# A change to a kernel

A Trainium2 kernel in raw Bass. Each change is traced through the code before it is run; then its result is given, and at the end why.

## The inputs

From the reference program:

~~~python
kernel_name = 'mk_decoder_preln_d1_seqx_r4_3ad1a2'
~~~

The reference program's inputs, by name, type and shape:

~~~text
x: float32 [4, 1024, 256]
ctx_1024: float32 [4, 77, 256]
mask_BxSxS2_ik1: int32 [4, 1024, 77]
L0_attn_Wq: float32 [256, 256]
L0_attn_bq: float32 [256]
L0_attn_Wk: float32 [256, 64]
L0_attn_bk: float32 [64]
L0_attn_Wv: float32 [256, 64]
L0_attn_bv: float32 [64]
L0_attn_Wo: float32 [256, 256]
L0_attn_bo: float32 [256]
L0_xattn_Wq: float32 [16, 256, 64]
L0_xattn_Wk: float32 [16, 256, 64]
L0_xattn_Wv: float32 [16, 256, 64]
L0_xattn_Wo: float32 [1024, 256]
L0_ffn_ln_scale: float32 [256]
L0_ffn_ln_bias: float32 [256]
L0_ffn_gate_w: float32 [8, 256]
L0_ffn_Wg: float32 [8, 256, 512]
L0_ffn_Wu: float32 [8, 256, 512]
L0_ffn_Wd: float32 [8, 512, 256]
L0_ffn_sWg: float32 [256, 512]
L0_ffn_sWu: float32 [256, 512]
L0_ffn_sWd: float32 [512, 256]
~~~

## The kernel

This version passes the check below. Parts that the changes do not touch are left out, as marked.

~~~python
import math
import concourse.bass as bass
from concourse import mybir
from contextlib import ExitStack
F32 = mybir.dt.float32
F32R = mybir.dt.float32r
BF16 = mybir.dt.bfloat16
I32 = mybir.dt.int32
U32 = mybir.dt.uint32
ALU = mybir.AluOpType
ACT = mybir.ActivationFunctionType
AX = mybir.AxisListType
P = 128
D = 256
KD = D // P
B = 4
S = 1024
TB = S // P
NT = B * TB
# ... lines 20 to 28 left out
NE = 8
TOP = 2
NTM = TOP * B * S // P + NE - 1
NSLOT = NTM * P
# ... lines 33 to 36 left out
HALF = 512
# ... lines 38 to 44 left out
def at(i, per, plus):
    return i * per + plus
def peeled(i, below):
    return isinstance(i, int) and i < below
# ... lines 49 to 74 left out
def phase_qkv(nc, T):
    X, ident, VA, q_parts, k_parts = T["X"], T["ident"], T["VA"], T["q_parts"], T["k_parts"]
    with ExitStack() as ctx:
        def sb(name, shape, dt=F32):
            return ctx.enter_context(nc.sbuf_tensor(name, shape, dt))
        def sem(name):
            return ctx.enter_context(nc.semaphore(name))
# ... lines 82 to 94 left out
        psT = ctx.enter_context(nc.psum_tensor("psT", [P, 2, HALF], F32))
# ... lines 96 to 114 left out
        stored = T["q_stored"]
# ... lines 116 to 121 left out
        def _(sp):
# ... lines 123 to 128 left out
            for i in range(NQ):
                e, b = i % 2, i // (S // HALF)
                tokens = slice(i % (S // HALF) * HALF, (i % (S // HALF) + 1) * HALF)
                for n, (m, rows) in enumerate(MS):
# ... lines 133 to 137 left out
                    sp.dma_start(to.rearrange("j r n -> r j n"), part.bitcast(F32)[0:rows, e, :, m, :]).then_inc(stored[e], 16)
# ... lines 139 to 159 left out
        def _(dve):
            def step(quad):
                def take_low(n):
                    if t := quad(2):
# ... lines 164 to 169 left out
                        dve.scalar_tensor_tensor(part[0:rows, e, 1, m, :], psQ[0:rows, m, :], bqk[0:rows, m:m + 1],
                                                 part.bitcast(F32)[0:rows, e, 0, m, :], ALU.add, ALU.subtract).then_inc(low_done, 1)
                if t := quad(0):
# ... lines 173 to 185 left out
                    dve.tensor_scalar(var_eps[:, e, :], mean_var[:, e, :, 1], LN_EPS, None, ALU.add).then_inc(veps_done, 1)
                take_low(0)
                take_low(1)
                if t := quad(0):
# ... lines 190 to 193 left out
                    for q in range(QUAD):
                        dve.tensor_scalar(xn[:, e, q, :], X[:, i * QUAD + q, :], mean_var[:, e, q, 0:1], rstd[:, e, q:q + 1],
                                          ALU.subtract, ALU.mult).then_inc(xn_done, 1)
                take_low(2)
                if t := quad(2):
                    i, e = t
                    dve.wait_ge(v_done, at(i, 1, 1))
                    dve.tensor_copy(VA[:, :, :, :].rearrange("p (g b) t v -> p b g t v", b=B)[:, i // (S // HALF), :, bass.ds(i % (S // HALF) * QUAD, QUAD), 0:HD],
# ... lines 202 to 204 left out
        def _(act):
# ... lines 206 to 211 left out
            act.activation(VA[:, :, :, :].rearrange("p g t v -> p (g t v)"), ident[:, 0:1].to_broadcast([P, NG * TB * VW]),
                           ACT.Copy, scale=0.0).then_inc(va_set, 1)
            act.wait_ge(va_set, 1)
            act.activation(VA[:, :, :, HD:HD + 1].rearrange("p g t v -> p (g t) v"),
                           ident[:, 0:1].rearrange("p (a v) -> p a v", a=1).to_broadcast([P, NG * TB, 1]),
                           ACT.Copy, bias=1.0, scale=0.0).then_inc(va_set, 1)
            act.wait_ge(w_loaded, 16 * 5)
            def step(quad):
                def turned(q):
                    if t := quad(1):
# ... lines 222 to 225 left out
                        act.activation(xnT[:, e, :, q * P:(q + 1) * P],
                                       psT[:, q % 2, 0:KD * P].rearrange("p (k n) -> p k n", k=KD), ACT.Copy).then_inc(xnT_done, 1)
                def part1(n):
                    if t := quad(2):
# ... lines 230 to 232 left out
                        if n == 0 and not peeled(i, 2):
                            act.wait_ge(stored[e], (i - e) // 2 * NSTORE)
# ... lines 235 to 293 left out
def phase_attention(nc, T):
    VA, OU, QS, KS, m_parts = T["VA"], T["OU"], T["QS"], T["KS"], T["m_parts"]
    loaded = T["loaded"]
    with ExitStack() as ctx:
        def sb(name, shape, dt=F32):
            return ctx.enter_context(nc.sbuf_tensor(name, shape, dt))
        def sem(name):
            return ctx.enter_context(nc.semaphore(name))
# ... lines 302 to 365 left out
        def _(pool):
            pool.memset(zero[:, :, :], 0.0).then_inc(zero_set, 1)
            pool.wait_ge(zero_set, 1)
            for rows in (T["xf_rows"], T["acc"]):
# ... lines 370 to 375 left out
            def maxima(g):
# ... lines 377 to 383 left out
                pool.tensor_tensor(max_parts[:, 1, :], neg_max[:, :], max_parts[:, 0, :], ALU.subtract).then_inc(m2_done, 1)
# ... lines 385 to 418 left out
        def _(act):
            def take_out(i, half):
                act.wait_ge(pv_done, count(i, NC, TB * (half + 1)))
                act.activation(OU[:, :, :].rearrange("p g (b n) -> p (g b) n", b=B)[:, i, half * HALF:(half + 1) * HALF], psO[:, 0, :],
                               ACT.Copy).then_inc(out_copied, 1)
# ... lines 424 to 503 left out
EARLY_TILES = 24
# ... lines 505 to 528 left out
def phase_self_out(nc, T):
    X, ident = T["X"], T["ident"]
    with ExitStack() as ctx:
        def sb(name, shape, dt=F32):
            return ctx.enter_context(nc.sbuf_tensor(name, shape, dt))
        def sem(name):
            return ctx.enter_context(nc.semaphore(name))
# ... lines 536 to 542 left out
        psU = ctx.enter_context(nc.psum_tensor("psU", [P, 2, HALF], F32))
        psY = ctx.enter_context(nc.psum_tensor("psY", [P, 2, HALF], F32))
# ... lines 545 to 550 left out
        y_done = sem("so_y_done")
# ... lines 552 to 561 left out
        def _(pool):
            pool.wait_ge(w_in, 32)
            with pool.Fori(0, NT) as i:
                pool.tensor_tensor(X[:, i, :], X[:, i, :], bo[:, :], ALU.add).then_inc(bias_added, 1)
                pool.wait_ge(bias_added, at(i, 1, 1))
        @block.tensor
        def _(pe):
            pe.wait_ge(w_in, 32)
            def step(tile):
                if t := tile(2):
# ... lines 572 to 575 left out
                    for k in range(KD):
                        mm = pe.matmul(psY[:, e, 0:D], ONT[:, e, k, :], wo[:, k, :], start=(k == 0), stop=(k == KD - 1))
                    mm.then_inc(y_done, 1)
# ... lines 579 to 597 left out
        def _(dve):
            def step(tile):
# ... lines 600 to 611 left out
                if t := tile(2):
                    i, e = t
                    dve.wait_ge(y_done, at(i, 1, 1))
                    dve.wait_ge(bias_added, at(i, 1, 1))
                    dve.tensor_tensor(X[:, i, :], psY[:, e, 0:D], X[:, i, :], ALU.add).then_inc(x_added, 1)
            staggered(dve, NT, (0, 1, 2), step)
        @block.scalar
        def _(act):
            def copy(i, e):
                act.wait_ge(turned, at(i, 1, 1))
                if not peeled(i, 2):
                    act.wait_ge(y_done, at(i, 1, -1))
                act.activation(ONT[:, e, :, :], psU[:, e, 0:D].rearrange("p (k n) -> p k n", k=KD), ACT.Copy).then_inc(turned_in, 1)
# ... lines 625 to 650 left out
def phase_context(nc, T):
    ident, VO, mx_kept, mx_in = T["ident"], T["VO"], T["mx_kept"], T["mx_in"]
    KX, cx, cxT, wk, wq, wv, wo, VX, VT = (T[f"cx_{n}"] for n in ("keys", "rows", "turned", "wk", "wq", "wv", "wo", "values", "products"))
    with ExitStack() as ctx:
        def sem(name):
            return ctx.enter_context(nc.semaphore(name))
# ... lines 657 to 759 left out
        def _(dve):
            def low(u):
                r, k = divmod(u, KD)
                dve.wait_ge(high_in, u + 1)
                dve.tensor_tensor(pair_columns(MA[:, :, 1, k, :], r), pair_banks(u), pair_columns(MA[:, :, 0, k, :], r),
                                  ALU.subtract).then_inc(low_in, 1)
            def norm_first():
# ... lines 767 to 771 left out
                for i in range(NORMED):
                    dve.wait_ge(T["x_mv_done"], i + 1)
                    dve.tensor_scalar(T["x_var_eps"][:, i:i + 1], T["x_mean_var"][:, i, 1:2], LN_EPS, None, ALU.add).then_inc(T["x_veps_done"], 1)
                for i in range(NORMED):
                    dve.wait_ge(T["x_rstd_done"], i + 1)
                    dve.tensor_scalar(T["x_xn"][:, i, :], T["X"][:, i, :], T["x_mean_var"][:, i, 0:1], T["x_rstd"][:, i:i + 1],
                                      ALU.subtract, ALU.mult).then_inc(T["x_xn_done"], 1)
# ... lines 779 to 794 left out
        def _(act):
            act.wait_ge(turned, 1)
            act.activation(cxT[:, :, :], psP[:, :, 0:CX], ACT.Copy).then_inc(turned_in, 1)
            for r in range(NPR):
                act.wait_ge(k_done, r + 1)
                act.activation(KX[:, r, :], psP[:, r % 2, 0:CX], ACT.Copy).then_inc(k_in, 1)
            for u in range(UNITS):
                r, k = divmod(u, KD)
                act.wait_ge(m_done, u + 1)
                act.activation(pair_columns(MA[:, :, 0, k, :], r), pair_banks(u), ACT.Copy).then_inc(high_in, 1)
            act.wait_ge(v_done, NPR)
            for u in range(0, UNITS, 2):
                act.wait_ge(p_done, u + 1)
                act.activation(pair_columns(VT[:, :, u % KD, :], u // KD), pair_banks(u + UNITS), ACT.Copy).then_inc(p_in[0], 1)
            act.wait_ge(mx_in, MX_KEPT)
            for n in range(0, BACK, 2):
                act.wait_ge(r_done, n + 1)
                to, source = back(n)
                act.activation(to, source, ACT.Copy).then_inc(r_in[0], 1)
def phase_cross(nc, T):
    X, XF, LG, ident, MX, VO = T["X"], T["XF"], T["LG"], T["ident"], T["MX"], T["VO"]
    mx_kept, mx_in = T["mx_kept"], T["mx_in"]
    with ExitStack() as ctx:
        def sb(name, shape, dt=F32):
            return ctx.enter_context(nc.sbuf_tensor(name, shape, dt))
        def sem(name):
            return ctx.enter_context(nc.semaphore(name))
# ... lines 822 to 831 left out
        gate = sb("gate_sb", [P, KD, NE])
# ... lines 833 to 840 left out
        scaled_gate = sb("n_scaled_gate", [P, 2, KD, NE])
        centred = sb("n_centred", [P, KD, NE])
        offset = sb("n_offset", [P, NE])
# ... lines 844 to 846 left out
        psY = ctx.enter_context(nc.psum_tensor("psYx", [P, 1, HALF], F32))
        L_LN, L_XT, L_S, L_SM, L_E, L_Y, L_XF, L_RT, L_LM, L_LG = LAGS = range(10)
        EARLY = 6
        RX, LX = slice(D, 2 * D), slice(D, D + NE)
# ... lines 851 to 875 left out
        y_done, y_in = sem("x_y_done"), sem("x_y_in")
# ... lines 877 to 882 left out
        def _(sp):
# ... lines 884 to 897 left out
            def keep(i):
                sp.wait_ge(xf_done, i + 1)
                sp.dma_start(T["xf_rows"][i * P:(i + 1) * P, :], XF[:, i, :]).then_inc(kept, 16)
                sp.dma_start(T["acc"][i * P:(i + 1) * P, :], X[:, i, :]).then_inc(kept, 16)
# ... lines 902 to 924 left out
        def _(pool):
            pool.memset(PX[:, :, XH * SC:NPK * P], 0.0).then_inc(const, 1)
            pool.wait_ge(const, 1)
            def scale_gate():
                pool.memset(over_d[:, :], 1.0 / D).then_inc(gate_ready, 1)
                pool.wait_ge(w_in, 32)
                for part in range(2):
                    pool.wait_ge(gate_ready, part + 1)
                    pool.tensor_tensor(scaled_gate[:, part, :, :], gate[:, :, :],
                                       affine[:, part, :].rearrange("p (k a) -> p k a", a=1).to_broadcast([P, KD, NE]), ALU.mult).then_inc(gate_ready, 1)
                pool.wait_ge(gate_ready, 3)
            def step(tile):
# ... lines 937 to 950 left out
                if (t := tile(L_E)) and isinstance(t[0], int) and t[0] < len(T["shared_split"]):
# ... lines 952 to 954 left out
                    pool.tensor_tensor(low[:, :, :], T["shared_raw"][n][:, :, :], high[:, :, :], ALU.subtract).then_inc(shared_low, 1)
                    pool.wait_ge(shared_low, n + 1)
                for n, lag in enumerate((L_Y, L_XF)):
                    if t := tile(lag):
                        i, e = t
                        pool.wait_ge(n_veps_done[n], at(i, 1, 1))
                        to = rstd_all[:, bass.ds(i, 1)] if n else n_rstd[:, e:e + 1]
# ... lines 962 to 965 left out
        def _(pe):
            def step(tile):
# ... lines 968 to 1003 left out
                if (t := tile(L_SM)) and isinstance(t[0], int) and t[0] == 0:
                    pe.wait_ge(gate_ready, 3)
                    for part in range(2):
                        for k in range(KD):
                            mm = pe.matmul(psY[:, 0, part * NE:(part + 1) * NE], over_d[:, :], scaled_gate[:, part, k, :],
                                           start=(k == 0), stop=(k == KD - 1))
                    mm.then_inc(gate_ready, 1)
                if t := tile(L_LM):
# ... lines 1012 to 1015 left out
                    if t := tile(L_Y):
                        pe.wait_ge(y_in, at(t[0], 1, 1))
                    for k in range(KD):
                        mm = pe.matmul(psY[:, 0, LX], xfT[:, e, k, :], centred[:, k, :], start=(k == 0), stop=(k == KD - 1))
                    mm.then_inc(l_done, 1)
                if t := tile(L_E):
                    i, e = t
                    if not peeled(i, 1):
                        pe.wait_ge(y_in, at(i, 1, 0))
                    else:
                        pe.wait_ge(gate_ready, 6)
                    for c in range(NPK):
                        if c % 4 == 0:
                            pe.wait_ge(e_in, at(i, 3, c // 4 + 1))
                        mm = pe.matmul(psY[:, 0, 0:D], ET[:, c, :], VO[:, i // TB, c, :], start=(c == 0), stop=(c == NPK - 1))
                    mm.then_inc(y_done, 1)
# ... lines 1032 to 1044 left out
        def _(dve):
# ... lines 1046 to 1061 left out
            def add_eps(n, t):
# ... lines 1063 to 1065 left out
                dve.tensor_scalar(out, source[:, 1:2], LN_EPS, None, ALU.add).then_inc(done, 1)
            def step(tile):
# ... lines 1068 to 1081 left out
                if t := tile(L_Y):
                    i, e = t
                    dve.wait_ge(y_done, at(i, 1, 1))
                    dve.tensor_tensor(X[:, i, :], psY[:, 0, 0:D], X[:, i, :], ALU.add).then_inc(y_in, 1)
                if t := tile(L_LG):
# ... lines 1087 to 1089 left out
                    dve.scalar_tensor_tensor(LG[:, i, :], psY[:, 0, LX], rstd_all[:, bass.ds(i, 1)], offset[:, :],
                                             ALU.mult, ALU.add).then_inc(l_in, 1)
# ... lines 1092 to 1096 left out
                if own:
                    i, e = own
                    dve.wait_ge(y_in, at(i, 1, 1))
# ... lines 1100 to 1118 left out
                if t := tile(L_XT):
                    i, e = t
                    dve.wait_ge(xt_high, at(i, 1, 1))
                    dve.tensor_tensor(xnT[1][:, e, :, :], psX[:, 0, 0:D].rearrange("p (k n) -> p k n", n=P), xnT[0][:, e, :, :],
                                      ALU.subtract).then_inc(xt_in, 1)
                if t := tile(L_XF):
                    i, e = t
                    dve.wait_ge(n_rstd_done[0], at(i, 1, 1))
                    dve.tensor_scalar(XF[:, i, :], X[:, i, :], n_mean_var[:, 0, e, 0:1], n_rstd[:, e:e + 1],
                                      ALU.subtract, ALU.mult).then_inc(xf_done, 1)
# ... lines 1129 to 1135 left out
                if (t := tile(L_LN)) and not peeled(t[0], NORMED):
# ... lines 1137 to 1140 left out
                    dve.tensor_scalar(xn[:, e, :], X[:, i, :], mean_var[:, e, 0:1], rstd[:, e:e + 1],
                                      ALU.subtract, ALU.mult).then_inc(xn_done, 1)
# ... lines 1143 to 1145 left out
                if (t := tile(L_SM)) and isinstance(t[0], int) and t[0] == 0:
                    dve.wait_ge(gate_ready, 4)
                    dve.tensor_tensor(centred[:, :, :], scaled_gate[:, 0, :, :],
                                      psY[:, 0, 0:NE].rearrange("p (a e) -> p a e", a=1).to_broadcast([P, KD, NE]), ALU.subtract).then_inc(gate_ready, 1)
                    dve.tensor_scalar(offset[:, :], psY[:, 0, NE:2 * NE], float(D), None, ALU.mult).then_inc(gate_ready, 1)
# ... lines 1151 to 1153 left out
        def _(act):
            def step(tile):
# ... lines 1156 to 1165 left out
                if t := tile(L_LM):
# ... lines 1167 to 1171 left out
                    act.activation(xfT[:, e, :, :], psX[:, 0, RX].rearrange("p (k n) -> p k n", n=P), ACT.Copy).then_inc(rt_in, 1)
                exps(range(0, EARLY))
                if t := tile(L_E):
                    i, e = t
                    for n, (first, tiles) in enumerate(EBANKS):
                        act.wait_ge(e_done, at(i, 3, n + 1))
                        if n == 0 and not peeled(i, 1):
                            act.wait_ge(y_done, at(i, 1, 0))
                        act.activation(ET[:, first:first + tiles, :], psE[:, n, 0:tiles * P].rearrange("p (c n) -> p c n", n=P),
                                       ACT.Copy).then_inc(e_in, 1)
                if t := tile(L_XT):
# ... lines 1183 to 1186 left out
                    act.activation(xnT[0][:, e, :, :], psX[:, 0, 0:D].rearrange("p (k n) -> p k n", n=P), ACT.Copy).then_inc(xt_high, 1)
                if (t := tile(L_S)) and isinstance(t[0], int) and t[0] < len(T["shared_split"]):
                    n = t[0]
                    act.wait_ge(shared_in, 16 * 3)
                    act.activation(T["shared_split"][n][0][:, :, :], T["shared_raw"][n][:, :, :], ACT.Copy).then_inc(shared_high, 1)
# ... lines 1192 to 1196 left out
EARLY_TILES = 24
LATE = NT - EARLY_TILES
END = EARLY_TILES + NTM
NALL = END + LATE
# ... lines 1201 to 1207 left out
NTV = NTM + NTM % 2
EXPERT_AT = HOT_AT + NHOT
LEARN_AT = EXPERT_AT + 1
SPLITS = [(x, m) for x in range(NE) for m in range(2)]
# ... lines 1212 to 1238 left out
def expert_places(nc, T):
    T["split"] = []
    for weight, tokens in (("WG", "X"), ("WU", "XF")):
        high, low = (nc.alloc_sbuf_tensor_at(f"m_{place}_split", [P, NE, KD, FI], F32R, offset=T["place"][place])
                     for place in (tokens, weight))
        T["split"].append((T[weight], high, low))
def phase_ffn(nc, T):
    ident, LG, WD, tile_expert, slots, tokens = (T[k] for k in ("ident", "LG", "WD", "tile_expert", "slots", "tokens"))
    xf_rows, acc, xt, x_in = T["xf_rows"], T["acc"], T["m_x"], T["m_x_in"]
    out = T["out"].rearrange("b s d -> (b s) d")
    first = EARLY_TILES * P
    SPLIT, SHARED = T["split"], T["shared_split"]
    swd_kept_rows = T["swd_kept"]
    with ExitStack() as ctx:
        def sb(name, shape, dt=F32):
            return ctx.enter_context(nc.sbuf_tensor(name, shape, dt))
        def sem(name):
            return ctx.enter_context(nc.semaphore(name))
        def psum(name, banks):
            return ctx.enter_context(nc.psum_tensor(name, [P, banks, HALF], F32))
        place = [T["place"]["WD"]]
# ... lines 1260 to 1266 left out
        yt = sb("m_y", [P, 3, D])
        assert nc.sbuf_base <= T["shared_from"]
        psG, psU, psT, psH, psY = psum("m_psG", 2), psum("m_psU", 2), psum("m_psT", 1), psum("m_psH", 1), psum("m_psY", 2)
        A3 = [P, NT, NE]
# ... lines 1271 to 1274 left out
        order = table("r_order", [P, NE])
# ... lines 1276 to 1278 left out
        chosen = table("r_chosen", [P, 2, NT, NE])
        both = table("r_both", A3)
        den = table("r_den", [P, NT])
        before = table("r_before", [P, P])
        ones = table("r_ones", [P, P])
        sums = table("r_sums", [P, 2, NT, NE])
        counts = table("r_counts", [P, NE])
        counts_i = table("r_counts_i", [P, NE], I32)
        tiles = table("r_tiles", [P, NE])
        ends = table("r_ends", [P, 2, NE])
# ... lines 1289 to 1298 left out
        pad = table("r_pad", [P, NTM])
        token_f = table("r_token_f", [P, NTM])
        expert = table("r_expert", [P, NTM])
# ... lines 1302 to 1304 left out
        hot_row_at = T["place"]["X"] + 4 * KD * FI * (NE - 2)
        hot_row = nc.alloc_sbuf_tensor_at("r_hot_row", [P, 2, COLS, P], F32R, offset=hot_row_at)
        assert 2 * COLS * P <= 2 * KD * FI
        assert place[0] <= T["place"]["WD"] + 4 * NE * KF * D
        LATE_WD = [nc.alloc_sbuf_tensor_at(f"m_late_wd{part}", [P, KF, D], F32R, offset=T["place"]["WD"] + 4 * KF * D * part) for part in range(2)]
        ps = psY[:, 1, :].rearrange("p (k t e) -> p k t e", k=2, e=NE)
        inverse = psY[:, 1, 0:VALUES * NTV]
# ... lines 1312 to 1315 left out
        y_done, y_in = sem("m_y_done"), sem("m_y_in")
        added = sem("m_added")
        acc_in = [sem("m_acc_even"), sem("m_acc_odd")]
        stored = [sem("m_stored_even"), sem("m_stored_odd")]
# ... lines 1320 to 1331 left out
        wd_high, wd_low = sem("m_wd_high"), sem("m_wd_low")
# ... lines 1333 to 1335 left out
        def shared(i):
            return isinstance(i, int) and (i < EARLY_TILES or i >= END)
        def number(i):
            return i if i < EARLY_TILES else i - NTM
        def of_slots(i):
            return i - EARLY_TILES
        def wait_low(eng, i):
            if isinstance(i, int) and i < EARLY_TILES:
                if low_on_pool(i):
                    eng.wait_ge(lows_pool, lows_on_pool(i))
                else:
                    eng.wait_ge(t_in, sum(not low_on_pool(n) for n in range(i + 1)))
            else:
                eng.wait_ge(t_in, at(i, 1, 1 - POOL_LOWS))
        def has_parts(i):
            return not isinstance(i, int) or EARLY_TILES <= i + 1 < END
        def steps(step, eng, beside=lambda s: None):
            for s in range(EARLY_TILES + 4):
                step(lambda lag, s=s: (s - lag, (s - lag) % 2) if s >= lag else None)
                beside(s)
            with eng.Fori(EARLY_TILES // 2 + 2, END // 2) as j:
                for e in range(2):
                    step(lambda lag, j=j, e=e: (j * 2 + (e - lag), (e - lag) % 2))
            for s in range(END // 2 * 2, NALL + 2):
                step(lambda lag, s=s: (s - lag, (s - lag) % 2) if s - lag < NALL else None)
        def turned_tile(i, e):
            return (xt[:, e, :] if shared(i) else psT[:, 0, 0:D]).rearrange("p (k n) -> p k n", n=P)
        def columns(ap, q, n):
            return ap[:, q * HOT:(q + 1) * HOT, :].rearrange("p t (c a) -> p (t c) a", a=1).to_broadcast([P, COLS, n])
        def numbers(ap, n):
            return ap[:, :].rearrange("p (a n) -> p a n", a=1).to_broadcast([P, COLS, n])
        @block.sync
        def _(sp):
            def rows(n):
                return slice(n * P, (n + 1) * P)
            def load(i):
                if i in (END, END + 1):
                    sp.wait_ge(t_done, i - 1 - EARLY_TILES)
                else:
                    wait_low(sp, i - 2)
                sp.dma_start(xt[:, i % 2, :], T["xf_turned"][number(i), :, :]).then_inc(x_in[i % 2], 16)
            def load_sum(n):
                if n >= 3:
                    sp.wait_ge(stored[(n - 3) % 2], 16 * ((n - 3) // 2 + 1))
                sp.dma_start(yt[:, n % 3, :], acc[rows(n), :]).then_inc(acc_in[n % 2], 16)
            def store(i, to):
                n = number(i)
                sp.wait_ge(y_in, i + 1)
                if n >= 2:
                    sp.wait_ge(stored[n % 2], 16 * (n // 2))
                sp.dma_start(to[rows(n), :], yt[:, n % 3, :]).then_inc(stored[n % 2], 16)
            sp.wait_ge(T["turned_kept"], 16 * NT)
            for part in range(2):
                sp.dma_start(swd_kept_rows[part, :, :, :], SHARED[2][part].bitcast(F32)[:, :, :]).then_inc(swd_kept, 16)
            for s in range(EARLY_TILES + 2):
                if s + 2 < EARLY_TILES:
                    load(s + 2)
                if s < NE:
                    if 0 < s <= POOL_EXPERTS:
                        sp.wait_ge(w_in, 32 * s)
                    for name in ("Wg", "Wu"):
                        sp.dma_start(T[name.upper()][:, s, :, :], T[name][s, :, :].rearrange("(k p) n -> p k n", p=P)).then_inc(w_in, 16)
                for x in (2 * (s - LEARN_AT), 2 * (s - LEARN_AT) + 1):
                    if 0 <= x < NE:
# ... lines 1400 to 1409 stand in the diff
            sp.wait_ge(wd_low, NTM)
            for part in range(2):
                sp.dma_start(LATE_WD[part].bitcast(F32)[:, :, :], swd_kept_rows[part, :, :, :]).then_inc(swd_in, 16)
            load(END + 3)
            sp.wait_ge(added, 16 * NTM)
            load_sum(EARLY_TILES)
            load_sum(EARLY_TILES + 1)
            for i in range(END, NALL):
                if i + 4 < NALL:
                    load(i + 4)
                store(i, out)
                if i + 2 < NALL:
                    load_sum(number(i + 2))
                if i - END < COPIES:
                    piece = slice((i - END) * (first // COPIES), (i - END + 1) * (first // COPIES))
                    sp.dma_start(out[piece, :].rearrange("(p r) d -> p (r d)", p=P),
                                 acc[piece, :].rearrange("(p r) d -> p (r d)", p=P)).then_inc(copied, 16)
            sp.wait_ge(copied, 16 * COPIES)
            for e in range(2):
                sp.wait_ge(stored[e], 16 * (NT // 2))
        @block.gpsimd
        def _(pool):
            pool.memset(ones[:, :], 1.0).then_inc(const, 1)
            pool.wait_ge(const, 1)
            pool.affine_select(out=before[:, :], in_=ones[:, :], compare_op=ALU.is_gt, fill=0.0,
                               base=0, pattern=[[1, P]], channel_multiplier=-1).then_inc(const, 1)
            pool.iota(order[:, :], [[-1, NE]], base=NE, channel_multiplier=0,
                      allow_small_or_imprecise_dtypes=True).then_inc(const, 1)
            pool.iota(tile_no[:, :], [[1, NTV]], base=0, channel_multiplier=0,
                      allow_small_or_imprecise_dtypes=True).then_inc(const, 1)
            pool.iota(row_no[:, :], [[1, P]], base=0, channel_multiplier=0,
                      allow_small_or_imprecise_dtypes=True).then_inc(const, 1)
            pool.iota(pad_row[:, :], [[0, 1]], base=0, channel_multiplier=1,
                      allow_small_or_imprecise_dtypes=True).then_inc(const, 1)
            pool.iota(token[:, :, :], [[P, NT], [0, TOP]], base=-NT * P, channel_multiplier=1,
                      allow_small_or_imprecise_dtypes=True).then_inc(const, 1)
            pool.wait_ge(const, NCONST)
            def gather(i):
                if i < EARLY_TILES + 2:
                    wait_low(pool, i - 2)
                else:
                    pool.wait_ge(t_done, i - 1 - EARLY_TILES)
                pool.indirect_dma_start(out=xt[:, i % 2, :], out_offset=None, in_=xf_rows,
                                        in_offset=bass.IndirectOffsetOnAxis(ap=tokens[:, of_slots(i):of_slots(i) + 1], axis=0)).then_inc(gathered[i % 2], 16)
            def add(i):
                pool.wait_ge(y_in, i + 1)
                if of_slots(i):
# ... lines 1457 to 1462 stand in the diff
                pool.tensor_tensor(xT[1][:, e, :, :], turned_tile(i, e), xT[0][:, e, :, :], ALU.subtract).then_inc(lows_pool, 1)
            def weight_part_low(k):
                x, m = SPLITS[k]
                w, high, low = SPLIT[m]
                pool.wait_ge(w_high, k + 1)
                pool.tensor_tensor(low[:, x, :, :], w[:, x, :, :], high[:, x, :, :], ALU.subtract).then_inc(lows_pool, 1)
            def hot_values(q):
                e = q % 2
                one = hot_tile.bitcast(F32)[:, e, :, 0, :]
                pool.wait_ge(hot_done, 2 * q + 1)
                pool.tensor_tensor(hot_tile[:, e, :, 1, :], one, columns(weight_high.bitcast(F32), q, NTV), ALU.mult).then_inc(tile_hot, 1)
                pool.tensor_tensor(hot_tile[:, e, :, 2, :], one, columns(weight_low, q, NTV), ALU.mult).then_inc(tile_hot, 1)
                pool.wait_ge(tile_hot, VALUES * q + 2)
                pool.tensor_tensor(hot_tile[:, e, :, 0, :], one, columns(token, q, NTV), ALU.mult).then_inc(tile_hot, 1)
            for s in range(EARLY_TILES):
                if low_on_pool(s):
                    token_low(s)
                for k in splits_at(s):
                    if k < POOL_SPLITS:
# ... lines 1482 to 1487 stand in the diff
            for i in range(EARLY_TILES, END + 2):
                if i + 1 < END:
                    gather(i + 1)
                if i == EARLY_TILES + 2:
                    for e in range(2):
                        pool.wait_ge(stored[e], 16 * (EARLY_TILES // 2))
                if i >= EARLY_TILES + 2:
                    add(i - 2)
            pool.wait_ge(added, 16 * NTM)
        @block.tensor
        def _(pe):
            def expert_of(i):
                return pe.value_load(tile_expert[0:1, bass.ds(of_slots(i), 1)], min_val=0, max_val=NE - 1)
            def step(tile):
                if tile(1) and not shared(tile(1)[0]):
                    if peeled(tile(1)[0], EARLY_TILES + 1):
                        pe.wait_ge(slots_done, 6)
                    expert = expert_of(tile(1)[0])
                if t := tile(2):
                    i, e = t
                    pe.wait_ge(h_done, at(i, 1, 1))
                    if not peeled(i, 1):
                        pe.wait_ge(ht_in, at(i, 1, 0))
                    for k in range(KF):
                        mm = pe.transpose(psH[:, 0, k * P:(k + 1) * P], SG[:, e, k * P:(k + 1) * P], ident[:, :])
                    mm.then_inc(ht_done, 1)
                if t := tile(1):
                    i, e = t
                    if isinstance(i, int) and i == EARLY_TILES:
                        pe.wait_ge(lows_pool, POOL_LOWS + POOL_SPLITS)
                        pe.wait_ge(w_low, len(SPLITS) - POOL_SPLITS)
                    wait_low(pe, i)
                    for n, (bank, done, read) in enumerate(((psG, g_done, silu_done), (psU, u_done, h_done))):
                        if not peeled(i, 2):
                            pe.wait_ge(read, at(i, 1, -1))
                        for k in range(KD):
                            for a, b in PRODUCTS:
                                w = SHARED[n][b][:, k, :] if shared(i) else SPLIT[n][1 + b][:, expert, k, :]
                                mm = pe.matmul(bank[:, e, :], xT[a][:, e, k, :], w, start=(k == 0 and (a, b) == PRODUCTS[0]),
                                               stop=(k == KD - 1 and (a, b) == PRODUCTS[-1]))
                        mm.then_inc(done, 1)
                if (t := tile(0)) and not shared(t[0]):
                    i, e = t
                    pe.wait_ge(gathered[e], at(i - e, 8, 16 - 8 * EARLY_TILES))
                    wait_low(pe, i - 1)
                    for k in range(KD):
                        mm = pe.transpose(psT[:, 0, k * P:(k + 1) * P], xt[:, e, k * P:(k + 1) * P], ident[:, :])
                    mm.then_inc(t_done, 1)
                if t := tile(2):
                    i, e = t
                    if not shared(i):
                        pe.wait_ge(wd_low, at(i, 1, 1 - EARLY_TILES))
                    elif i == END:
                        pe.wait_ge(swd_in, 32)
                    pe.wait_ge(ht_in, at(i, 1, 1))
                    if peeled(i, EARLY_TILES + 1):
                        e_bank = 0
                        if i:
                            pe.wait_ge(y_in, i)
                    else:
                        e_bank = e
                        pe.wait_ge(y_in, at(i, 1, -1))
                    for k in range(KF):
                        for a, b in PRODUCTS:
                            w = LATE_WD[b] if isinstance(i, int) and i >= END else SHARED[2][b]
                            mm = pe.matmul(psY[:, e_bank, 0:D], HL[a][:, e, k, :], w[:, k, :],
                                           start=(k == 0 and (a, b) == PRODUCTS[0]), stop=(k == KF - 1 and (a, b) == PRODUCTS[-1]))
                    mm.then_inc(y_done, 1)
# ... lines 1556 to 1572 left out
        def _(dve):
# ... lines 1574 to 1577 left out
            def route():
# ... lines 1579 to 1585 left out
                dve.tensor_tensor(ex[:, :, :], LG[:, :, :], over_e(top[:, :]), ALU.subtract).then_inc(max_off, 1)
                yield
                dve.wait_ge(exp_done, 1)
                link(dve.tensor_reduce(total[:, :], ex[:, :, :], axis=AX.X, op=ALU.add))
# ... lines 1590 to 1592 left out
                for c in range(TOP):
# ... lines 1594 to 1600 left out
                    if c == 0:
                        link(dve.scalar_tensor_tensor(probs[:, :, :], chosen[:, 0, :, :], -2.0, probs[:, :, :], ALU.mult, ALU.add))
                        yield
                dve.tensor_tensor(both[:, :, :], chosen[:, 0, :, :], chosen[:, 1, :, :], ALU.add).then_inc(chosen_done, 1)
                yield
                link(dve.tensor_tensor(den[:, :], best[:, 0, :], best[:, 1, :], ALU.add))
                link(dve.tensor_scalar(den[:, :], den[:, :], TOPK_EPS, None, ALU.add))
# ... lines 1608 to 1612 left out
                link(dve.tensor_tensor(weight_low[:, :, :], weight[:, :, :], weight_high.bitcast(F32)[:, :, :], ALU.subtract))
# ... lines 1614 to 1617 left out
                while shift < NT:
                    link(dve.tensor_copy(sums[:, 1 - a, 0:shift, :], sums[:, a, 0:shift, :]))
                    link(dve.tensor_tensor(sums[:, 1 - a, shift:NT, :], sums[:, a, shift:NT, :], sums[:, a, 0:NT - shift, :], ALU.add))
# ... lines 1621 to 1623 left out
                link(dve.tensor_scalar(counts[:, :], sums[:, a, NT - 1, :], float(P - 1), None, ALU.add))
# ... lines 1625 to 1630 left out
                while shift < NE:
                    link(dve.tensor_copy(ends[:, 1 - c, 0:shift], ends[:, c, 0:shift]))
                    link(dve.tensor_tensor(ends[:, 1 - c, shift:NE], ends[:, c, shift:NE], ends[:, c, 0:NE - shift], ALU.add))
# ... lines 1634 to 1636 left out
                link(dve.tensor_tensor(tiles[:, :], ends[:, c, :], tiles[:, :], ALU.subtract))
                yield
                link(dve.tensor_scalar(tiles[:, :], tiles[:, :], float(P), None, ALU.mult))
                link(dve.tensor_tensor(slot[:, :, :], ps[:, 0, :, :], sums[:, a, :, :], ALU.add))
                link(dve.tensor_tensor(slot[:, :, :], slot[:, :, :], over_t(tiles[:, :]), ALU.add))
                yield
                link(dve.tensor_tensor(slot[:, :, :], ps[:, 1, :, :], slot[:, :, :], ALU.subtract))
                for k in range(TOP):
                    link(dve.tensor_tensor(value[:, :, :], chosen[:, k, :, :], slot[:, :, :], ALU.mult))
                    link(dve.tensor_reduce(slot_of[:, :, k], value[:, :, :], axis=AX.X, op=ALU.add, negate=True))
# ... lines 1647 to 1652 left out
                dve.scalar_tensor_tensor(slot_row[:, :, :], slot_tile[:, :, :], -float(P), slot_of[:, :, :], ALU.mult, ALU.add).then_inc(slots_done, 1)
                yield
                link(dve.tensor_scalar(expert[:, :], tile_no[:, 0:NTM], ends[:, c, 0:1], None, ALU.is_ge))
                for x in range(1, NE - 1):
                    link(dve.scalar_tensor_tensor(expert[:, :], tile_no[:, 0:NTM], ends[:, c, x:x + 1], expert[:, :], ALU.is_ge, ALU.add))
                    if x == NE // 2 - 1:
                        yield
                dve.tensor_copy(tile_expert[:, :], expert[:, :]).then_inc(slots_done, 1)
            def one_hot_tiles(q):
                if q == 0:
                    dve.wait_ge(slots_done, 1)
                if q >= 2:
                    dve.wait_ge(sums_done, q)
                dve.tensor_tensor(hot_tile[:, q % 2, :, 0, :], numbers(tile_no, NTV), columns(slot_tile, q, NTV), ALU.is_equal).then_inc(hot_done, 1)
            def one_hot_rows(q):
                dve.tensor_tensor(hot_row[:, q % 2, :, :], numbers(row_no, P), columns(slot_row, q, P), ALU.is_equal).then_inc(hot_done, 1)
            def slots_learn():
                dve.wait_ge(sums_done, 1 + NHOT)
                dve.tensor_scalar(pad[:, :], inverse[:, 0:NTM], 0.0, pad_row[:, 0:1], ALU.is_equal, ALU.mult).then_inc(slots_done, 1)
                dve.tensor_copy(slots[:, :], inverse[:, NTV:NTV + NTM]).then_inc(slots_done, 1)
                dve.wait_ge(slots_done, 4)
                dve.tensor_tensor(slots[:, :], inverse[:, 2 * NTV:2 * NTV + NTM], slots[:, :], ALU.add).then_inc(slots_done, 1)
                dve.scalar_tensor_tensor(token_f[:, :], inverse[:, 0:NTM], float(NT * P), pad[:, :], ALU.add, ALU.add).then_inc(hot_done, 1)
                dve.wait_ge(hot_done, 2 * NHOT + 1)
                dve.tensor_copy(tokens[:, :], token_f[:, :]).then_inc(slots_done, 1)
            def step(tile):
                now = tile(0)
                beside = isinstance(now[0], int) and now[0] < EARLY_TILES + 2 if now else False
                if t := tile(2):
                    i, e = t
                    dve.wait_ge(ht_high, at(i, 1, 1))
                    dve.tensor_tensor(HL[1][:, e, :, :], psH[:, 0, :].rearrange("p (k n) -> p k n", n=P), HL[0][:, e, :, :],
                                      ALU.subtract).then_inc(ht_in, 1)
                if beside:
                    first_piece(now[0])
                if t := tile(1):
                    i, e = t
                    dve.wait_ge(silu_done, at(i, 1, 1))
                    dve.wait_ge(u_done, at(i, 1, 1))
                    dve.tensor_tensor(SG[:, e, :], psU[:, e, :], SG[:, e, :], ALU.mult).then_inc(h_done, 1)
                if (t := tile(0)) and not (isinstance(t[0], int) and t[0] < EARLY_TILES and low_on_pool(t[0])):
                    i, e = t
                    dve.wait_ge(t_high, at(i, 1, 1))
# ... lines 1696 to 1719 stand in the diff
                    if k >= POOL_SPLITS:
                        x, m = SPLITS[k]
                        w, high, low = SPLIT[m]
                        dve.wait_ge(w_high, k + 1)
                        dve.tensor_tensor(low[:, x, :, :], w[:, x, :, :], high[:, x, :, :], ALU.subtract).then_inc(w_low, 1)
            def first_piece(s):
                if s <= HOT_AT or s == EXPERT_AT:
                    next(chain, None)
                if 0 <= s - HOT_AT < NHOT:
                    one_hot_tiles(s - HOT_AT)
                if s == LEARN_AT:
                    slots_learn()
                weight_low_part(s, 0)
            def second_piece(s):
                if s < HOT_AT or s == EXPERT_AT:
                    next(chain, None)
                if 0 <= s - HOT_AT < NHOT:
                    one_hot_rows(s - HOT_AT)
                weight_low_part(s, 1)
            steps(step, dve)
        @block.scalar
        def _(act):
            def step(tile):
                if t := tile(2):
                    i, e = t
                    act.wait_ge(ht_done, at(i, 1, 1))
                    if not peeled(i, 2):
                        act.wait_ge(y_done, at(i, 1, -1))
                    act.activation(HL[0][:, e, :, :], psH[:, 0, :].rearrange("p (k n) -> p k n", n=P), ACT.Copy).then_inc(ht_high, 1)
                if t := tile(1):
                    i, e = t
                    act.wait_ge(g_done, at(i, 1, 1))
                    if not peeled(i, 2):
                        act.wait_ge(ht_done, at(i, 1, -1))
                    act.activation(SG[:, e, :], psG[:, e, :], ACT.Silu).then_inc(silu_done, 1)
                if t := tile(0):
                    i, e = t
                    if shared(i):
                        act.wait_ge(x_in[e], 16 * (number(i) // 2 + 1))
                    else:
                        act.wait_ge(t_done, at(i, 1, 1 - EARLY_TILES))
# ... lines 1761 to 1766 stand in the diff
                        act.wait_ge(slots_done, 6)
                        act.wait_ge(wd_in, 16 * NE)
                        act.wait_ge(swd_kept, 32)
                    x = act.value_load(tile_expert[0:1, bass.ds(of_slots(i) + 1, 1)], min_val=0, max_val=NE - 1)
                    act.wait_ge(y_done, at(i, 1, 1))
                    act.activation(SHARED[2][0][:, :, :], WD[:, x, :, :], ACT.Copy).then_inc(wd_high, 1)
            def beside(s):
                if s == 0:
                    act.wait_ge(max_off, 1)
                    act.activation(ex[:, :, :], ex[:, :, :], ACT.Exp).then_inc(exp_done, 1)
                for k in splits_at(s):
                    x, m = SPLITS[k]
                    w, high, low = SPLIT[m]
                    if x < POOL_EXPERTS and m == 0:
                        act.wait_ge(w_in, 32 * (x + 1))
                    if k == POOL_SPLITS:
                        act.wait_ge(w_in, 16 * 2 * NE)
                        act.wait_ge(sums_done, 1 + NHOT)
                    act.activation(high[:, x, :, :], w[:, x, :, :], ACT.Copy).then_inc(w_high, 1)
            steps(step, act, beside)
def decoder_layer(nc, T):
    with ExitStack() as ctx:
        def dram(name, shape, dt):
            return nc.dram_tensor(name, shape, dt, kind="Internal").ap()
        T["place"] = {}
        def sb(stack, name, shape, dt=F32):
            T["place"][name] = -(-nc.sbuf_base // 32) * 32
            T[name] = stack.enter_context(nc.sbuf_tensor(name, shape, dt))
        T["q_parts"] = dram("q_parts", [B, 2, NKV, GH, HD, S], F32)
        T["k_parts"] = dram("k_parts", [B, 2, NKV, HD, S], F32)
        T["m_parts"] = dram("m_parts", [NG, 2, 2 * GH * HALF], F32)
        T["xf_rows"] = dram("xf_rows", [NT * P + P, D], F32)
        T["swd_kept"] = dram("swd_kept", [2, P, KF, D], F32)
        T["xf_turned"] = dram("xf_turned", [NT, P, D], F32)
        T["acc"] = dram("acc", [NT * P + P, D], F32)
# ... lines 1802 to 1807 left out
        with ExitStack() as attention:
# ... lines 1809 to 1812 left out
            with ExitStack() as stacks:
                sb(stacks, "QS", [P, SLOTS, GH // 2, S], F32R)
                sb(stacks, "KS", [P, SLOTS, S], F32R)
                T["q_stored"] = [stacks.enter_context(nc.semaphore(f"q_stored_{e}")) for e in ("even", "odd")]
# ... lines 1817 to 1824 left out
        sb(ctx, "LG", [P, NT, NE])
        with ExitStack() as cross:
# ... lines 1827 to 1836 left out
            T["m_x_in"] = [ctx.enter_context(nc.semaphore(f"m_x_{e}")) for e in ("even", "odd")]
            phase_cross(nc, T)
        with ExitStack() as experts:
            sb(experts, "slots", [P, NTM])
            sb(experts, "tokens", [P, NTM], U32)
            sb(experts, "tile_expert", [P, NTM], I32)
            sb(experts, "WG", [P, NE, KD, FI])
            sb(experts, "WU", [P, NE, KD, FI])
            sb(experts, "WD", [P, NE, KF, D])
# ... lines 1846 to 1882 left out
~~~

## The check

Each version is built for the chip and then run in the instruction-level simulator with its race detector on. The run must end, and the outputs must be finite and agree with the reference within bounds. A version can fail by a data race, a semaphore race, a deadlock, NaN or inf, wrong values, a read of memory that it has not written, or a refusal by the build. The simulator fills memory that was never written with NaN and refuses most reads of bytes that still belong to an earlier tile.

## Change 1, to the kernel above

~~~diff
--- before.py
+++ after.py
@@ -1400,10 +1400,6 @@
                         if x == 0:
                             sp.wait_ge(slots_done, 6)
                         sp.dma_start(WD[:, x, :, :], T["Wd"][x, :, :].rearrange("(k p) n -> p k n", p=P)).then_inc(wd_in, 16)
-                if s >= 2:
-                    store(s - 2, acc)
-                if s < EARLY_TILES:
-                    load_sum(s)
             for i in range(END, END + 3):
                 load(i)
             sp.wait_ge(swd_kept, 32)
@@ -1457,6 +1453,11 @@
                     pool.wait_ge(added, 16 * of_slots(i))
                 pool.indirect_dma_start(out=acc, out_offset=bass.IndirectOffsetOnAxis(ap=tokens[:, of_slots(i):of_slots(i) + 1], axis=0),
                                         in_=yt[:, i % 2, :], in_offset=None, compute_op=ALU.add).then_inc(added, 16)
+            def add_rows(i):
+                pool.wait_ge(y_in, i + 1)
+                if i >= 2:
+                    pool.wait_ge(stored[i % 2], 16 * (i // 2))
+                pool.dma_start(acc[i * P:(i + 1) * P, :], yt[:, i % 3, :], accum_op=ALU.add).then_inc(stored[i % 2], 16)
             def token_low(i):
                 e = i % 2
                 pool.wait_ge(t_high, i + 1)
@@ -1482,6 +1483,10 @@
                         weight_part_low(k)
                 if 0 <= s - HOT_AT < NHOT:
                     hot_values(s - HOT_AT)
+                if s >= 2:
+                    add_rows(s - 2)
+            for i in range(EARLY_TILES - 2, EARLY_TILES):
+                add_rows(i)
             pool.wait_ge(lows_pool, POOL_LOWS + POOL_SPLITS)
             pool.wait_ge(slots_done, 6)
             gather(EARLY_TILES)
@@ -1696,24 +1701,26 @@
                     dve.tensor_tensor(xT[1][:, e, :, :], turned_tile(i, e), xT[0][:, e, :, :], ALU.subtract).then_inc(t_in, 1)
                 if beside:
                     second_piece(now[0])
-                if t := tile(2):
+                if (t := tile(2)) and peeled(t[0], EARLY_TILES):
+                    t = None
+                if t:
                     i, e = t
                     dve.wait_ge(y_done, at(i, 1, 1))
                     if shared(i):
                         n = number(i)
-                        bank = 0 if i < EARLY_TILES else e
-                        dve.wait_ge(acc_in[n % 2], 16 * (n // 2 + 1))
-                        dve.tensor_tensor(yt[:, n % 3, :], psY[:, bank, 0:D], yt[:, n % 3, :], ALU.add).then_inc(y_in, 1)
+                        dve.wait_ge(acc_in[n % 2], 16 * ((n - EARLY_TILES) // 2 + 1))
+                        dve.tensor_tensor(yt[:, n % 3, :], psY[:, e, 0:D], yt[:, n % 3, :], ALU.add).then_inc(y_in, 1)
                     else:
                         if peeled(i, EARLY_TILES + 2):
                             dve.wait_ge(stored[(i - 3) % 2], 16 * ((i - 3) // 2 + 1))
                         else:
                             dve.wait_ge(added, at(i, 16, -16 * (EARLY_TILES + 1)))
                         dve.tensor_scalar(yt[:, e, :], psY[:, e, 0:D], slots[:, bass.ds(of_slots(i), 1)], None, ALU.mult).then_inc(y_in, 1)
-                    if has_parts(i):
-                        x = dve.value_load(tile_expert[0:1, bass.ds(of_slots(i) + 1, 1)], min_val=0, max_val=NE - 1)
-                        dve.wait_ge(wd_high, at(i, 1, 2 - EARLY_TILES))
-                        dve.tensor_tensor(SHARED[2][1][:, :, :], WD[:, x, :, :], SHARED[2][0][:, :, :], ALU.subtract).then_inc(wd_low, 1)
+                if (t := tile(2)) and has_parts(t[0]):
+                    i, e = t
+                    x = dve.value_load(tile_expert[0:1, bass.ds(of_slots(i) + 1, 1)], min_val=0, max_val=NE - 1)
+                    dve.wait_ge(wd_high, at(i, 1, 2 - EARLY_TILES))
+                    dve.tensor_tensor(SHARED[2][1][:, :, :], WD[:, x, :, :], SHARED[2][0][:, :, :], ALU.subtract).then_inc(wd_low, 1)
             chain = route()
             def weight_low_part(s, n):
                 for k in splits_at(s - 1)[n:n + 1]:
@@ -1761,6 +1768,12 @@
                     if not peeled(i, 2):
                         act.wait_ge(u_done, at(i, 1, -1))
                     act.activation(xT[0][:, e, :, :], turned_tile(i, e), ACT.Copy).then_inc(t_high, 1)
+                if (t := tile(2)) and peeled(t[0], EARLY_TILES):
+                    i, e = t
+                    act.wait_ge(y_done, i + 1)
+                    if i >= 3:
+                        act.wait_ge(stored[(i - 3) % 2], 16 * ((i - 3) // 2 + 1))
+                    act.activation(yt[:, i % 3, :], psY[:, 0, 0:D], ACT.Copy).then_inc(y_in, 1)
                 if (t := tile(2)) and has_parts(t[0]):
                     i, e = t
                     if peeled(i, EARLY_TILES):
~~~

### Trace

1. The diff, hunk by hunk.
 - sync: the early `store(s - 2, acc)` and `load_sum(s)` go. These touch `yt`, `acc`, `stored`, `acc_in` and a wait on `y_in`.
 - gpsimd: new `add_rows(i)` waits on `y_in` and `stored[i % 2]`, then issues an accumulating DMA of `yt[:, i % 3, :]` into `acc`, incrementing `stored`.
 - gpsimd loop: `add_rows(s - 2)` for s >= 2, then `add_rows(22)` and `add_rows(23)`, placed before the `lows_pool` and `slots_done` waits and `gather(EARLY_TILES)`.
 - vector: tiles below 24 drop out of the psY drain, the late `acc_in` count is rebased and the bank becomes `e`. The `wd_low` part moves under its own `tile(2)` test.
 - scalar: tiles below 24 copy `psY[:, 0, 0:D]` to `yt[:, i % 3, :]` and increment `y_in`.

2. Constants. NT = 32, EARLY_TILES = 24, NTM = 64 + 7 = 71, END = 95, NALL = 103. `steps` runs s = 0..27 unrolled, then symbolic 28..93, then 94..104. Tile lag 2 covers i = 0..25 in the first part.

3. Sync removal: does the late path still count right? `load_sum(24)` is now the first increment of `acc_in[0]`, giving 16. DVE waits 16 * ((24 - 24) // 2 + 1) = 16. n = 25 waits 16 on `acc_in[1]`, and n = 26 waits 32. `load_sum(26)` follows `store(95)`, whose wait `y_in` >= 96 means that DVE has used the first load. `load_sum(24)` waits `stored[1]` >= 16 * 11, which the pool's odd adds supply. The counts agree.

4. Sync's other early work: does it lose a guard? `load(s + 2)` keeps its own `wait_low(sp, i - 2)`, the weight loads keep `w_in`, and WD keeps `slots_done` >= 6. None rested on the removed `y_in` wait for its own destination.

5. Scalar copy: operands and buffers. ScalarE may read PSUM and write SBUF. PE puts tiles 0..24 in bank 0 and waits `y_in` >= i before each, so tile i's matmul follows the copy of i - 1. The routing reads `ps` and `inverse` use bank 1. For `yt` slot i % 3, the copy waits `stored[(i - 3) % 2]` >= 16 * ((i - 3) // 2 + 1). At i = 3 that is `stored[0]` >= 16, tile 0's add. At i = 23 it is `stored[0]` >= 16 * 11, tile 20's. Slot reuse is closed.

6. Two engines now increment `y_in`. Can DVE's increment for i = 24 arrive before ACT's 24th? DVE waits `y_done` >= 25. PE issues that matmul only after `y_in` >= 24, which only ACT's increments can make true. The two sources are ordered.

7. `add_rows` itself. The Trainium skill's DMA page allows accumulate only from GpSimd, which is the issuer here. The same page warns that an accumulate beside another access of its bytes loses data. Here each tile owns its own rows, and the indirect adds begin only after both `stored` reach 16 * 12. On one parity, `stored[i % 2]` >= 16 * (i // 2) leaves one DMA in flight. The transfer is sound.

8. Slot handover to expert tiles. DVE at i = 24 writes slot 0 after `stored[1]` >= 176, tile 21's add. At i = 25 it writes slot 1 after `stored[0]` >= 192, tile 22's add. At i = 26 it waits `added` >= 16. This closes, provided the adds are issued.

9. Does the pool's in-order stream block itself in the early loop? At pool trip s = 2, `add_rows(0)` needs `y_in` >= 1, ACT's copy at the end of its step 2. That needs PE's step 2, lag 2. PE there needs G and U of tile 1, whose low part comes from pool trip 1 or DVE. No later pool work is needed. Middle trip s = 12: `add_rows(10)` needs y_done 11 from PE step 12, whose lag-1 tile is 11, made low by DVE's step 11. Tile 12's low is made by DVE as well. No cycle in these trips.

10. The last trips. Pool trip s = 23 issues `add_rows(21)`, needing `y_in` >= 22, from PE step 23, where tile 23 is shared and no gather is involved. That passes. Next comes
 `for i in range(EARLY_TILES - 2, EARLY_TILES): add_rows(i)`,
 starting with `add_rows(22)`: `pool.wait_ge(y_in, 23)`. Only afterwards stands `gather(EARLY_TILES)`. Who raises `y_in` to 23? ACT's copy of i = 22, after `act.wait_ge(y_done, 23)`. DVE contributes only from i = 24.

11. Who raises `y_done` to 23? PE at step s = 24, in its second `tile(2)` block with i = 22. Ahead of it in the same step is
 `if (t := tile(0)) and not shared(t[0])`, with i = 24. `shared(24)` is false, since 24 < 24 and 24 >= 95 both fail. So PE executes `pe.wait_ge(gathered[e], at(i - e, 8, 16 - 8 * EARLY_TILES))` = `gathered[0]` >= 192 + 16 - 192 = 16.

12. Can `gathered[0]` reach 16 another way? Its increment is in `gather(i)` with i even. The first call is `gather(24)`, behind `add_rows(22)` and `add_rows(23)` in the pool's stream. The calls in the later loop come after it. PE's waits are in its program order, so the psY matmul of tile 22 cannot pass the wait on `gathered`. At this point `y_done` is 22 (tiles 0..21) and `y_in` is 22.

13. The circle: pool waits `y_in` >= 23; ACT waits `y_done` >= 23; PE waits `gathered[0]` >= 16; pool has not issued the gather. In the old code the pool waited for no `y_in` before `gather(24)`, since the stores were on sync. The circle comes wholly from the new placement and depends on no timing. PE's `steps` call lies in left-out lines, but its `step` body is printed and its lags match the other engines.

14. Remaining place: the `wd_low` part on DVE still runs for i = 23, because `has_parts(23)` is true. It no longer follows a DVE wait on `y_done`, but it waits `wd_high` >= 1, which ACT issues after `y_done` >= 24. That is ordered, though never reached.

15. Weighing: counts, slots, banks and semaphore sources hold. The one fault is the circular wait among pool, PE and ACT at tiles 22 and 24, certain on every schedule and met before any output completes. The forecast is a hang.

Verdict before the run: it deadlocks (chance of passing: 3 in 100).

### Result

The version deadlocked.

~~~text
DeadlockException: Deadlock detected!
simulate(): machine quiescent with 7 timeline(s) still parked — deadlock:
  Core 0: ACT waits for PE, PE waits for PL, PL waits for ACT.
  The program has branches, so an instruction said to be still to come may never run.
  Core 0: ACT is stuck at I-20141 (EventSemaphore, just before kernel.py:1770): m_t_done (Sem220) is 0 and must be >= 1. PE I-18344 (Matmult, kernel.py:1539) would add 1, but comes 2 instructions after I-18342, where PE is stuck; 6 more instructions would add to it.
  Core 0: PE is stuck at I-18342 (EventSemaphore, just before kernel.py:1539): m_gathered_even (Sem218) is 0 and must be >= 16. PL I-16817 (DMACopy, kernel.py:1448) would add 16, but comes 6 instructions after I-16807, where PL is stuck; 35 more instructions would add to it.
  Core 0: PL is stuck at I-16807 (EventSemaphore, just before kernel.py:1460): m_y_in (Sem232) is 22 and must be >= 23. ACT I-20145 (Activation, kernel.py:1776) would add 1, but comes 3 instructions after I-20141, where ACT is stuck; 16 more instructions would add to it.
  Core 0: DVE is stuck at I-19528 (TensorTensor, kernel.py:1701): m_t_high (Sem221) is 24 and must be >= 25. ACT I-20142 (Activation, kernel.py:1770) would add 1, but comes 1 instruction after I-20141, where ACT is stuck; 14 more instructions would add to it.
  Core 0: SP is stuck at I-16580 (DMACopy, kernel.py:1376): m_t_done (Sem220) is 0 and must be >= 70. PE I-18344 (Matmult, kernel.py:1539) would add 1, but comes 2 instructions after I-18342, where PE is stuck; 6 more instructions would add to it.
~~~

## Trying a fix

Steps 10 to 13 found it: PL holds at m_y_in 22 for 23 before the gather that PE needs for m_gathered_even 16, and ACT needs PE's m_t_done 1. The repair must issue gather(24) before add_rows(22), and likewise gather(25), for PE's next step, before add_rows(23).

~~~diff
--- before.py
+++ after.py
@@ -1486,6 +1486,4 @@
                 if s >= 2:
                     add_rows(s - 2)
-            for i in range(EARLY_TILES - 2, EARLY_TILES):
-                add_rows(i)
             pool.wait_ge(lows_pool, POOL_LOWS + POOL_SPLITS)
             pool.wait_ge(slots_done, 6)
@@ -1494,4 +1492,6 @@
                 if i + 1 < END:
                     gather(i + 1)
+                if i < EARLY_TILES + 2:
+                    add_rows(i - 2)
                 if i == EARLY_TILES + 2:
                     for e in range(2):
~~~

The pool now issues gathers 24 and 25, then add 22, gather 26, then add 23. Gather 26 needs only t_done 1, which PE reaches before tile 22's product. Both adds precede the waits for stored 192 and every indirect add. The risk is a race or wrong value in the expert or late part, which the hang hid; the printed counts and slot handovers close there, so a pass is likely. Chance of passing: 86 in 100.

The patched version stopped with an error in the simulator.

~~~text
RuntimeError: Attempt to update semaphore #236 m_stored_even but it's being used by a software dma
~~~

### A second try, on top of the first

The first fault is gone: no circle is reported, and a fault that it hid now shows. The simulator refuses an update of m_stored_even by anything other than the software DMAs that already use it. The change made add_rows, issued from gpsimd, increment stored[i % 2], while store(i, out) on sync still increments the same pair for tiles 24 to 31; store(END) is the first to meet stored[0]. The odd twin has the same slip. The repair must keep the issuers' counts apart. The counter added is fed only by gpsimd's indirect adds, so add_rows can join it and no new semaphore is needed. One add in flight keeps each count exact: tile i - 3's add is then 16 * (i - 2), expert counts gain 16 * 24, and stored starts at tile 24.

~~~diff
--- before.py
+++ after.py
@@ -1376,12 +1376,12 @@
                 sp.dma_start(xt[:, i % 2, :], T["xf_turned"][number(i), :, :]).then_inc(x_in[i % 2], 16)
             def load_sum(n):
-                if n >= 3:
-                    sp.wait_ge(stored[(n - 3) % 2], 16 * ((n - 3) // 2 + 1))
+                if n >= EARLY_TILES + 3:
+                    sp.wait_ge(stored[(n - 3) % 2], 16 * ((n - 3 - EARLY_TILES) // 2 + 1))
                 sp.dma_start(yt[:, n % 3, :], acc[rows(n), :]).then_inc(acc_in[n % 2], 16)
             def store(i, to):
                 n = number(i)
                 sp.wait_ge(y_in, i + 1)
-                if n >= 2:
-                    sp.wait_ge(stored[n % 2], 16 * (n // 2))
+                if n >= EARLY_TILES + 2:
+                    sp.wait_ge(stored[n % 2], 16 * ((n - EARLY_TILES) // 2))
                 sp.dma_start(to[rows(n), :], yt[:, n % 3, :]).then_inc(stored[n % 2], 16)
             sp.wait_ge(T["turned_kept"], 16 * NT)
@@ -1408,5 +1408,5 @@
                 sp.dma_start(LATE_WD[part].bitcast(F32)[:, :, :], swd_kept_rows[part, :, :, :]).then_inc(swd_in, 16)
             load(END + 3)
-            sp.wait_ge(added, 16 * NTM)
+            sp.wait_ge(added, 16 * END)
             load_sum(EARLY_TILES)
             load_sum(EARLY_TILES + 1)
@@ -1423,5 +1423,5 @@
             sp.wait_ge(copied, 16 * COPIES)
             for e in range(2):
-                sp.wait_ge(stored[e], 16 * (NT // 2))
+                sp.wait_ge(stored[e], 16 * (LATE // 2))
         @block.gpsimd
         def _(pool):
@@ -1450,13 +1450,12 @@
             def add(i):
                 pool.wait_ge(y_in, i + 1)
-                if of_slots(i):
-                    pool.wait_ge(added, 16 * of_slots(i))
+                pool.wait_ge(added, 16 * i)
                 pool.indirect_dma_start(out=acc, out_offset=bass.IndirectOffsetOnAxis(ap=tokens[:, of_slots(i):of_slots(i) + 1], axis=0),
                                         in_=yt[:, i % 2, :], in_offset=None, compute_op=ALU.add).then_inc(added, 16)
             def add_rows(i):
                 pool.wait_ge(y_in, i + 1)
-                if i >= 2:
-                    pool.wait_ge(stored[i % 2], 16 * (i // 2))
-                pool.dma_start(acc[i * P:(i + 1) * P, :], yt[:, i % 3, :], accum_op=ALU.add).then_inc(stored[i % 2], 16)
+                if i:
+                    pool.wait_ge(added, 16 * i)
+                pool.dma_start(acc[i * P:(i + 1) * P, :], yt[:, i % 3, :], accum_op=ALU.add).then_inc(added, 16)
             def token_low(i):
                 e = i % 2
@@ -1494,10 +1493,7 @@
                 if i < EARLY_TILES + 2:
                     add_rows(i - 2)
-                if i == EARLY_TILES + 2:
-                    for e in range(2):
-                        pool.wait_ge(stored[e], 16 * (EARLY_TILES // 2))
                 if i >= EARLY_TILES + 2:
                     add(i - 2)
-            pool.wait_ge(added, 16 * NTM)
+            pool.wait_ge(added, 16 * END)
         @block.tensor
         def _(pe):
@@ -1713,7 +1709,7 @@
                     else:
                         if peeled(i, EARLY_TILES + 2):
-                            dve.wait_ge(stored[(i - 3) % 2], 16 * ((i - 3) // 2 + 1))
+                            dve.wait_ge(added, 16 * (i - 2))
                         else:
-                            dve.wait_ge(added, at(i, 16, -16 * (EARLY_TILES + 1)))
+                            dve.wait_ge(added, at(i, 16, -16))
                         dve.tensor_scalar(yt[:, e, :], psY[:, e, 0:D], slots[:, bass.ds(of_slots(i), 1)], None, ALU.mult).then_inc(y_in, 1)
                 if (t := tile(2)) and has_parts(t[0]):
@@ -1773,5 +1769,5 @@
                     act.wait_ge(y_done, i + 1)
                     if i >= 3:
-                        act.wait_ge(stored[(i - 3) % 2], 16 * ((i - 3) // 2 + 1))
+                        act.wait_ge(added, 16 * (i - 2))
                     act.activation(yt[:, i % 3, :], psY[:, 0, 0:D], ACT.Copy).then_inc(y_in, 1)
                 if (t := tile(2)) and has_parts(t[0]):
~~~

Only gpsimd's DMAs now raise added and only sync's raise stored. Every accumulate waits for the one before, so added 16 * i means that tiles 0 to i - 1 have landed, which covers slot reuse, the first expert add and sync's late loads. The new risks are a missed count and sums or copies at the end that no run has yet reached. The counts close by hand, and an add's completion waits for no later instruction, so no new circle arises. Chance of passing: 86 in 100.

The patched version passed the check.

The pass confirms that the gather order and the split of the counts hold together; the first try's run had tested the order without the split. Nothing was run on a chip. Both faults are cured, with more order than needed: the early adds touch disjoint rows, yet only one is now in flight, where the parity counts let two overlap. A pair of semaphores for `add_rows` alone would keep that overlap, but was not tried.

## Why change 1 failed

The deciding rule comes from the code: each engine runs its stream in order, and a wait holds everything behind it. In the kernel before the change, `store` ran on sync, so Pool reached `gather(EARLY_TILES)` without waiting on `y_in`. A chip would hang too: every increment that could satisfy one of the three waits stands behind another of them.

The second fault has a rule of its own, which comes from the simulator's refusal: a semaphore that a software DMA raises may not also be raised by another kind of source. The Trainium skill's DMA page makes a DMA issued from GpSimd a software one and a DMA issued from SP a hardware one. Before the change sync alone raised `stored`, for the early and the late tiles alike, and gpsimd's DMAs had `gathered` and `added` to themselves. No run shows what a chip does with such a shared pair.

The trace in hindsight. Steps 10 to 12 decided it. Step 13 is false in one link, "ACT waits `y_done` >= 23": ACT is stuck earlier in that step, at `t_done` >= 1 for tile 24. PE closes the circle either way, since its `t_done` and `y_done` increments both stand behind the gather wait.

Step 15's "counts, slots, banks and semaphore sources hold. The one fault" is false. Step 3 counted gpsimd's increments of `stored` and found the numbers right, but did not ask whether gpsimd's and sync's DMAs may raise one semaphore. Step 7's "The transfer is sound" missed the same point. It also did not ask what orders the adds after the DMAs that write the initial rows of `acc` and raise `kept`; no wait on `kept` is printed.

The parity counts of steps 3, 5, 7 and 8 were never carried to a pass, as the patched version counts the early adds on `added`.

To carry over. When work that waits on a pipeline's late result moves to another engine's queue, check at the boundary between tile kinds whether it now stands ahead of an issue, here a gather, that an earlier stage of the same pipeline step needs. Check also who else raises the semaphore that it takes along: right totals do not make a software and a hardware DMA fit to share one.
